# A change to a kernel

A Trainium2 kernel in raw Bass. Each change is traced through the code before it is run; then its result is given, and at the end why.

## The inputs

From the reference program:

~~~python
kernel_name = 'mk_early_fusion_d1_tok_img768_r4_90fc40'
~~~

The reference program's inputs, by name, type and shape:

~~~text
x: float32 [8, 96, 96, 3]
txt: float32 [8, 128, 192]
L0_tok_W_proj: float32 [768, 192]
L0_tok_b_proj: float32 [192]
L0_tok_cls_token: float32 [1, 1, 192]
L0_tok_pos_embedding: float32 [37, 192]
L0_attn_qkv_w: float32 [576, 192]
L0_attn_qkv_b: float32 [576]
L0_attn_out_w: float32 [192, 192]
L0_attn_out_b: float32 [192]
L0_ffn_weights_in: float32 [21, 192]
L0_ffn_weights_out: float32 [21, 192]
~~~

## The kernel

This version passes the check below. Parts that the changes do not touch are left out, as marked.

~~~python
from contextlib import ExitStack
import concourse.bass as bass
from concourse import mybir
ALU = mybir.AluOpType
ACT = mybir.ActivationFunctionType
F32 = mybir.dt.float32
BF16 = mybir.dt.bfloat16
F32R = mybir.dt.float32r
AX_X = mybir.AxisListType.X
B = 8
IMG = 37
TXT = 128
S = IMG + TXT
D = 192
H, HD = 12, 16
HALF, HH = D // 2, H // 2
KC = 6
STRIDE = 8
KT = (S + STRIDE - 1) // STRIDE
KI = (IMG + STRIDE - 1) // STRIDE
IB = 3
NODES = 21
EPS = 1e-5
SCALE = HD ** -0.5
DX = D + NODES
WX = 3 * D + NODES
SLOTS = 1 + TXT
TILES = ([("txt", b, 1) for b in range(0, 4)] + [("img", 0, 3), ("img", 3, 3), ("img", 6, 2)]
         + [("txt", b, 1) for b in range(4, 8)])
N = len(TILES)
PATCH_LOADS = [(0, 1), (1, 2), (2, 4), (4, 6)]
IMAGES = [n for n in range(N) if TILES[n][0] == "img"]
TEXT_RUNS = [(0, 0, 4), (7, 4, 4)]
RUNS = [(0, 1, 2, 3), (4, 5, 6), (7, 8, 9, 10)]
MOMENTS = [0, 1, 2, 3, 7, 8, 4, 5, 6, 9, 10]
TURNS = [(0, 1), (2, 3), (4,), (5,), (6,), (7, 8), (9, 10)]
SCALES = [(0, 7), (7, 10), (10, 11)]
TAILS = [(0, 7), (7, 11)]
OUT_SETS = [[(0, 1), (2, 3), (4, 5), (6,)], [(7, 8), (9, 10)]]
ADDS = [(g, s) for g in range(len(TAILS)) for s in OUT_SETS[g]]
BY_VECTOR = [(4, 5), (7, 8)]
ROW_LEVEL5 = NODES
ROW_LEVEL6 = ROW_LEVEL5 + 11
ROW_REST = ROW_LEVEL6 + 5
ROWS = ROW_REST + 1
STACK = 3 * ROWS
def rows(n):
    kind, _, count = TILES[n]
    return TXT if kind == "txt" else IMG * count
def keys(n):
    kind, _, count = TILES[n]
    return KT if kind == "txt" else KI * count
RANGES = ["x0", "x1", "im"]
PIECES = {"k": [("k0", 0, 96), ("k1", 64, 32)],
          "kv": [("k1", 0, 64), ("v0", 0, 64)],
          "v": [("v1", 0, 96), ("v0", 64, 32)],
          "q": [("q0", 0, 96), ("q1", 64, 32)],
          "qn": [("q1", 0, 64)]}
GROUPS = list(PIECES)
LG = PIECES["qn"][0][2]
def half_index(half):
    return "qkv".index(half[0]) * 2 + int(half[1])
def qkv(r, groups=GROUPS):
    return [("qkv", r, g) for g in groups]
FRONT = (qkv("x0", ["k", "kv"]) + [("turn", 2), ("turn", 3), ("turn", 4)] + qkv("x0", ["v"])
         + [("means",)] + qkv("im", ["k", "kv", "v"]) + [("gain",), ("turn", 5), ("turn", 6)] + qkv("x0", ["q", "qn"])
         + qkv("im", ["q", "qn"]) + [("dots", 0)])
UNITS_AT = {
    0: qkv("x1", ["k"]) + [("dots", 1), ("vbd", 0, 2), ("vbd", 2, 2)] + qkv("x1", ["kv"]),
    1: qkv("x1", ["q"]) + [("logits", 0, 4)],
    2: qkv("x1", ["qn"]) + [("logits", 4, 3)],
    3: qkv("x1", ["v"]) + [("vbd", 4, 2)],
    4: [("vbd", 6, 1)],
    5: [("logits", 7, 4)],
    7: [("vbd", 7, 2)],
    9: [("vbd", 9, 2)],
}
for step in range(N - 1):
    if ("dots", step + 1) not in UNITS_AT.setdefault(step, []):
        UNITS_AT[step].append(("dots", step + 1))
UNITS = [u for u in FRONT if u[0] != "turn"] + [u for s in sorted(UNITS_AT) for u in UNITS_AT[s]]
PREPARE_AT = {0: [("qk", "im", 0)], 1: [("qk", "im", 1)], 2: [("qk", "x1", 0)], 3: [("qk", "x1", 1)],
              4: [("spread", 4)], 5: [("spread", 5)], 6: [("spread", 6)], 7: [("spread", 7)]}
LAG_VALUES, LAG_PROJECT = 1, 2
STEPS = N + LAG_PROJECT
VECTOR_READS = ("dots", "means")
WARM_UP = 9
RING = 2
def leading(s):
    return [u for u in UNITS_AT.get(s, [])[:1] if u[0] == "qkv"]
def out_of_bank(unit):
    return sum(1 for u in UNITS[:UNITS.index(unit) + 1] if u[0] not in VECTOR_READS)
def vbd_unit(n):
    return [u for u in UNITS if u[0] == "vbd" and u[1] <= n < u[1] + u[2]][0]
def logits_unit(n):
    return [u for u in UNITS if u[0] == "logits" and u[1] <= n < u[1] + u[2]][0]
def range_of(n):
    kind, first, _ = TILES[n]
    return "im" if kind == "img" else "x0" if first < 4 else "x1"
def spreads(n):
    _, first, _ = TILES[n]
    return {"x0": 4 + first + 1, "im": 12, "x1": 12 + 2 * (first - 4 + 1)}[range_of(n)]
def normalised(n):
    return sum(1 if TILES[i][0] == "txt" else 2 for i in range(n + 1))
def build(nc, patch_in, emb_in, txt, wqkv, bqkv, wo, wo_rows_in, wout,
          ident_d, identb_d, mask_txt_d, mask_img_d, mask_end_d, head_cols_d, parts,
          out):
    with ExitStack() as ctx:
        def sb(name, shape, dt=F32):
            return ctx.enter_context(nc.sbuf_tensor(name, shape, dt))
        def sem(name):
            return ctx.enter_context(nc.semaphore(name))
        ident = sb("ident", [128, 128])
        identb = sb("identb", [128, 128], BF16)
        mask_txt = sb("mask_txt", [TXT, H * (KT + 2)], BF16)
        mask_img = sb("mask_img", [IB * IMG, H * (IB * KI + 2)], BF16)
        mask_end = sb("mask_end", [rows(IMAGES[-1]), H * (keys(IMAGES[-1]) + 2)], BF16)
        head_cols = sb("head_cols", [HALF, HH])
        patch_sb = sb("patch_sb", [128, KC, B * IMG + D])
        emb_sb = sb("emb_sb", [IMG + 2, B * IMG + D])
        wqkv_sb = sb("wqkv_sb", [HALF, 2, WX])
        wqkv_hi = sb("wqkv_hi", [HALF, 2, WX], F32R)
        wqkv_lo = sb("wqkv_lo", [HALF, 2, WX], F32R)
        bqkv_sb = sb("bqkv_sb", [128, len(GROUPS)])
        wo_sb = sb("wo_sb", [HALF + 1, 2, DX])
        wo_rows = sb("wo_rows", [HALF, 2, 2, HALF + 1])
# ... lines 127 to 150 left out
        lgT_i = sb("lgT_i", [LG + NODES, B * IMG])
        q_x = sb("q_x", [HALF, 2, B, TXT])
        q_i = sb("q_i", [HALF, 2, B * IMG])
        kv_x = sb("kv_x", [HALF, 4, B, SLOTS])
        kv_i = sb("kv_i", [HALF, 4, 1 + B * IMG])
        qk_x = sb("qk_x", [HALF, 2, 2, B, TXT])
        qk_i = sb("qk_i", [HALF, 2, 2, B * IMG])
        spread_x = sb("spread_x", [HALF, B, 4, HH, KT])
        spread_i = sb("spread_i", [HALF, 4, B, HH, KI])
        vbd = sb("vbd", [HH * KT, N, 2, HALF])
        sc = sb("sc", [128, RING, H * (KT + 2)])
        ps = sb("ps", [128, RING, 2, HH * KT])
        bandp = sb("bandp", [128, N, 2, H])
        pb = sb("pb", [128, RING, 2, D])
        mx = sb("mx", [128, N, H])
        sm = sb("sm", [128, N, H])
        rsm = sb("rsm", [128, N, H])
        pT = sb("pT", [HH * KT, RING, 2, 128])
        dots = sb("dots", [128, N, 2, H])
        bandv = sb("bandv", [HALF, RING, 2, 2, 128])
        oT = sb("oT", [HALF + 1, RING, 2, 128])
        gl = sb("gl", [128, N, NODES])
        on = sb("on", [128, N, NODES])
        co = sb("co", [128, N, ROWS])
        co_stack = sb("co_stack", [128, N, 3, ROWS], F32R)
        coT = sb("coT", [STACK, N, 128], F32R)
        bank = [ctx.enter_context(nc.psum_tensor(f"bank{i}", [128, 512], F32)) for i in range(8)]
        R = bank[0:3]
        B_SC, B_BAND, B_PT, B_PV, B_PROJ = bank[3:8]
        B_EMB = [B_PV, B_PROJ, R[2]]
        B_LN = [B_SC, B_BAND, B_PT]
        ld_ident, ld_masks, ld_heads, ld_emb = sem("ld_ident"), sem("ld_masks"), sem("ld_heads"), sem("ld_emb")
        ld_patch = [sem(f"ld_patch{i}") for i in range(len(PATCH_LOADS))]
        ld_txt = [sem(f"ld_txt{i}") for i in range(len(TEXT_RUNS))]
        ld_wqkv, ld_wo, ld_ff = sem("ld_wqkv"), sem("ld_wo"), sem("ld_ff")
        expo_set, pads_set, small_set = sem("expo_set"), sem("pads_set"), sem("small_set")
        ones_set, idle_set = sem("ones_set"), sem("idle_set")
        emb_done, emb_out = sem("emb_done"), sem("emb_out")
        stats1, moments1, eps1, rstd1 = sem("stats1"), sem("moments1"), sem("eps1"), sem("rstd1")
        w_hi, w_lo = sem("w_hi"), sem("w_lo")
        xn_ready, xnT_psum = sem("xn_ready"), sem("xnT_psum")
        xnT_hi, xnT_lo = sem("xnT_hi"), sem("xnT_lo")
        unit_done = sem("unit_done")
        unit_out, befores_set = sem("unit_out"), sem("befores_set")
        dots_ready, dots_added = sem("dots_ready"), sem("dots_added")
        qk_ready = {r: sem(f"qk_ready_{r}") for r in RANGES}
        spread_ready = sem("spread_ready")
        sc_psum, max_ready, sc_shifted, sc_exp = sem("sc_psum"), sem("max_ready"), sem("sc_shifted"), sem("sc_exp")
        sum_ready, inv_ready, p_ready = sem("sum_ready"), sem("inv_ready"), sem("p_ready")
        bandp_ready, pb_ready = sem("bandp_ready"), sem("pb_ready")
        p_psum, pT_ready, band_parts, band_ready = sem("p_psum"), sem("pT_ready"), sem("band_parts"), sem("band_ready")
        pv_psum, oT_ready = sem("pv_psum"), sem("oT_ready")
        proj_psum, h2_ready = sem("proj_psum"), sem("h2_ready")
        stats2, moments2, eps2, rstd2 = sem("stats2"), sem("moments2"), sem("eps2"), sem("rstd2")
        centred, average_set, dev_ready = sem("centred"), sem("average_set"), sem("dev_ready")
        gelu_ready, tree, co_ready = sem("gelu_ready"), sem("tree"), sem("co_ready")
        co_parts, co_high = sem("co_parts"), sem("co_high")
        kept = sem("kept")
        wout_split, wout_ready, ident_r_set = sem("wout_split"), sem("wout_ready"), sem("ident_r_set")
        coT_psum, coT_ready = sem("coT_psum"), sem("coT_ready")
        ff_psum, res_ready, stored = sem("ff_psum"), sem("res_ready"), sem("stored")
        def tokens(text, image, n):
            _, first, count = TILES[n]
            if TILES[n][0] == "txt":
                return text[:, first] if len(text.shape) == 3 else text[:, :, first]
            cols = slice(first * IMG, (first + count) * IMG)
            return image[:, cols] if len(image.shape) == 2 else image[:, :, cols]
        def turned_tokens(i, part):
            tiles = TURNS[i]
            n, b = tiles[0], B_LN[i % len(B_LN)][0:HALF, :]
            if len(tiles) == 2:
                first = TILES[n][1]
                return xnT_x[part][:, :, first:first + 2, :], b.rearrange("p (b g t) -> p g b t", b=2, g=2)
            return tokens(xnT_x[part], xnT_i[part], n), two(b, n)
        def strided(view, dims):
            return bass.AP(view.tensor, view.offset, [tuple(view.ap[0])] + [tuple(d) for d in dims])
        def values(n):
            _, first, _ = TILES[n]
            if TILES[n][0] == "txt":
                return strided(kv_x[:, 2, first, 0:1], [(1, 2), (B * SLOTS, 2), (1, TXT)])
            return strided(kv_i[:, 2, first * IMG:first * IMG + 1], [(1, 2), (1 + B * IMG, 2), (1, rows(n))])
        def scores(buf, n):
            k = keys(n) + 2
            return buf[0:rows(n), 0:H * k].rearrange("p (h k) -> p h k", h=H)
        def half_heads(view, half, lo, hi):
            return view[:, half * HH:(half + 1) * HH, lo:hi]
        def per_head(view, k):
            return view.unsqueeze(2).broadcast_to([view.shape[0], H, k])
        def two(view, n, cols=128):
            return view[:, 0:2 * cols].rearrange("p (g t) -> p g t", g=2)[:, :, 0:rows(n)]
        def ff_place(n):
            for tiles_of, banks in zip(OUT_SETS, ((B_SC, B_PT, B_BAND, R[2]), (B_PV, B_PROJ))):
                for b, tiles in zip(banks, tiles_of):
                    if n in tiles:
                        return b, D * tiles.index(n)
        def co_banks(g):
            return (R[0:2], R[1:2])[g]
        def qk_operands(r, half, w):
            if r == "im":
                return qk_i[:, w, half], q_i[:, half], kv_i[:, half, 1 - w:1 - w + B * IMG]
            b = 4 * RANGES.index(r)
            return (qk_x[:, w, half, b:b + 4], q_x[:, half, b:b + 4], kv_x[:, half, b:b + 4, 1 - w:1 - w + TXT])
        def coefficient_parts(g):
            lo, hi = TAILS[g]
            return (co_stack[:, lo:hi, 0:3:2, :], co_stack[:, lo:hi, 1, :],
                    co[:, lo:hi, :].unsqueeze(2).broadcast_to([128, hi - lo, 2, ROWS]))
        def turned(g):
            return sum((hi - lo + 3) // 4 for lo, hi in TAILS[:g + 1])
        block = ctx.enter_context(nc.Block())
        @block.sync
        def _(sp):
# ... lines 262 to 272 left out
            for _, tiles in ADDS:
# ... lines 274 to 279 left out
                a, m = tiles[0], rows(tiles[0])
                sp.dma_start(out[0:m, a:a + len(tiles), :], h2[0:m, a:a + len(tiles), 0:D]).then_inc(stored, 16)
            sp.wait_ge(stored, 16 * len(ADDS))
        @block.gpsimd
        def _(pool):
# ... lines 285 to 292 left out
            def inverse_deviation(rs, raised, mv, tiles, eps_sem, rstd_sem, count):
                nc.gpsimd.tensor_scalar(raised[:, tiles], mv[:, tiles, 1], EPS, None, ALU.add).then_inc(eps_sem, 1)
                pool.wait_ge(eps_sem, count)
                nc.gpsimd.tensor_tensor(rs[:, tiles], raised[:, tiles], expo[:, tiles], ALU.pow).then_inc(rstd_sem, 1)
# ... lines 297 to 300 left out
            pool.wait_ge(ld_ident, 16)
            nc.gpsimd.tensor_copy(ident_r[:, :], ident[:, :]).then_inc(ident_r_set, 1)
            pool.wait_ge(rstd1, len(RUNS))
            nc.gpsimd.tensor_tensor(dev1[:, :], dev1[:, :], rs1[:, :], ALU.mult).then_inc(dev_ready, 1)
            def befores():
                pool.wait_ge(unit_out, out_of_bank(("qkv", "im", "v")))
                nc.gpsimd.tensor_copy(kv_x[:, :, :, 0], kv_i[:, :, IMG::IMG]).then_inc(befores_set, 1)
            def products(r, half):
                pool.wait_ge(unit_out, out_of_bank(("qkv", r, ("q", "qn")[half])))
                for w in range(2):
                    o, q, k = qk_operands(r, half, w)
                    nc.gpsimd.tensor_tensor(o, q, k, ALU.mult).then_inc(qk_ready[r], 1)
            def head_mask(m):
                return head_cols[:, :].unsqueeze(1).unsqueeze(3).broadcast_to([HALF, 4, HH, m])
            def spread_images():
                for p in range(4):
                    nc.gpsimd.tensor_tensor(
                        spread_i[:, p],
                        strided(kv_i[:, p, 1:2], [(IMG, B), (0, HH), (STRIDE, KI)]),
                        head_cols[:, :].unsqueeze(1).unsqueeze(3).broadcast_to([HALF, B, HH, KI]),
                        ALU.mult).then_inc(spread_ready, 1)
            def spread_image_keys(b):
                nc.gpsimd.tensor_tensor(
                    spread_x[:, b, :, :, 0:KI],
                    strided(kv_i[:, 0, 1 + b * IMG:2 + b * IMG], [(1 + B * IMG, 4), (0, HH), (STRIDE, KI)]),
                    head_mask(KI), ALU.mult).then_inc(spread_ready, 1)
            def spread_text_keys(b):
                first_text = STRIDE * KI - IMG
                nc.gpsimd.tensor_tensor(
                    spread_x[:, b, :, :, KI:KT],
                    strided(kv_x[:, 0, b, 1 + first_text:2 + first_text],
                            [(B * SLOTS, 4), (0, HH), (STRIDE, KT - KI)]),
                    head_mask(KT - KI), ALU.mult).then_inc(spread_ready, 1)
# ... lines 334 to 350 left out
            def band_sum(n):
                pool.wait_ge(band_parts, n + 1)
                nc.gpsimd.tensor_tensor(bandv[:, n % RING, 1, :, 0:rows(n)], bandv[:, n % RING, 1, :, 0:rows(n)],
                                        bandv[:, n % RING, 0, :, 0:rows(n)], ALU.add).then_inc(band_ready, 1)
            pool.wait_ge(ld_heads, 16)
            pool.wait_ge(pads_set, 1)
            pool.wait_ge(unit_out, out_of_bank(("qkv", "x0", "v")))
            for b in range(4):
                spread_text_keys(b)
# ... lines 360 to 363 left out
            for s in range(STEPS):
# ... lines 365 to 368 left out
                for what, *of in PREPARE_AT.get(s, []):
                    if what == "spread":
                        i = of[0]
                        pool.wait_ge(unit_out, out_of_bank(("qkv", "x1", "v")))
                        spread_text_keys(i)
                        spread_image_keys(i)
# ... lines 375 to 382 left out
        def _(act):
            for i, (a, b, k) in enumerate(TEXT_RUNS):
                if i == 1:
                    act.dma_start(ident[:, :], ident_d).then_inc(ld_ident, 16)
                act.dma_start(h[:, a:a + k, 0:D], txt[:, b:b + k, :]).then_inc(ld_txt[i], 16)
            act.dma_start(head_cols[:, :], head_cols_d).then_inc(ld_heads, 16)
            act.dma_start(identb[:, :], identb_d).then_inc(ld_masks, 16)
            act.dma_start(mask_txt[:, :], mask_txt_d).then_inc(ld_masks, 16)
            act.dma_start(mask_img[:, :], mask_img_d).then_inc(ld_masks, 16)
            act.dma_start(mask_end[:, :], mask_end_d).then_inc(ld_masks, 16)
            def xnT_out(i):
                act.wait_ge(xnT_psum, i + 1)
                dst, src = turned_tokens(i, 0)
                nc.scalar.activation(dst, src, ACT.Copy).then_inc(xnT_hi, 1)
            def unit_evict(u):
                what = UNITS[u]
                act.wait_ge(unit_done, u + 1)
                if what[0] == "vbd":
                    _, n, count = what
# ... lines 402 to 409 left out
                if what[0] == "logits":
                    _, n, count = what
                    act.wait_ge(dev_ready, 1)
                    for i in range(count):
                        m = rows(n + i)
                        last = nc.scalar.activation(h[0:m, n + i, D:DX], R[u % 3][0:m, i * NODES:(i + 1) * NODES],
                                                    ACT.Copy, scale=dev1[0:m, n + i:n + i + 1])
                    last.then_inc(unit_out, 1)
                    return
                _, r, group = what
# ... lines 420 to 427 left out
                for half, first, size in PIECES[group]:
# ... lines 429 to 437 left out
                    place += size
                last.then_inc(unit_out, 1)
            def exponent(n):
                act.wait_ge(sc_shifted, n + 1)
                s = sc[0:rows(n), n % RING, 0:H * (keys(n) + 2)]
                nc.scalar.activation(s, s, ACT.Exp, scale=SCALE).then_inc(sc_exp, 1)
            def repeat_band(n):
                m = rows(n)
                act.wait_ge(bandp_ready, n + 1)
                nc.scalar.activation(pb[0:m, n % RING].rearrange("p w (h f) -> p (w h) f", h=H),
                                     bandp[0:m, n].rearrange("p w h -> p (w h)").unsqueeze(2)
                                     .broadcast_to([m, 2 * H, HD]), ACT.Copy).then_inc(pb_ready, 1)
            def pT_out(n):
                k = HH * keys(n)
                act.wait_ge(p_psum, n + 1)
                nc.scalar.activation(pT[0:k, n % RING, :, 0:rows(n)], two(B_PT[0:k, :], n),
                                     ACT.Copy).then_inc(pT_ready, 1)
            def h2_out(n):
                m = rows(n)
                act.wait_ge(proj_psum, n + 1)
                if n == IMAGES[0]:
                    act.wait_ge(small_set, 4)
                nc.scalar.activation(h2[0:m, n, :], B_PROJ[0:m, 0:DX], ACT.Copy).then_inc(h2_ready, 1)
            def gelu(g, tiles):
                act.wait_ge(h2_ready, tiles[-1] + 1)
                act.wait_ge(rstd2, g + 1)
                for n in tiles:
                    nc.scalar.activation(gl[:, n, :], h2[:, n, D:DX], ACT.Gelu,
                                         scale=rs2[:, n:n + 1]).then_inc(gelu_ready, 1)
            def coT_out(g):
                lo, hi = TAILS[g]
                for i, a in enumerate(range(lo, hi, 4)):
                    b = min(a + 4, hi)
                    act.wait_ge(coT_psum, turned(g - 1) + i + 1)
                    nc.scalar.activation(coT[:, a:b, :].rearrange("p n t -> p (n t)"),
                                         co_banks(g)[i][0:STACK, 0:(b - a) * 128], ACT.Copy).then_inc(coT_ready, 1)
# ... lines 474 to 508 left out
            def keep(adds):
                for i in adds:
                    _, tiles = ADDS[i]
                    a, k, m = tiles[0], len(tiles), rows(tiles[0])
                    b, c = ff_place(a)
                    act.wait_ge(ff_psum, i + 1)
                    nc.scalar.activation(h2[0:m, a:a + k, 0:D], b[0:m, c:c + k * D].rearrange("p (t f) -> p t f", t=k),
                                         ACT.Copy).then_inc(kept, 1)
# ... lines 517 to 521 left out
        def _(dve):
            def moments(src, st, mv, n, stats_sem, moments_sem, count):
                m = rows(n)
                nc.vector.bn_stats(st[0:m, n, :], src[0:m, n, 0:D]).then_inc(stats_sem, 1)
                dve.wait_ge(stats_sem, count)
                nc.vector.bn_aggr(mv[0:m, n, :], st[0:m, n, :]).then_inc(moments_sem, 1)
            def xn_out(n):
                m = rows(n)
                nc.vector.tensor_scalar(xn[0:m, n, :], h[0:m, n, 0:D], mv1[0:m, n, 0:1], rs1[0:m, n:n + 1],
                                        ALU.subtract, ALU.mult).then_inc(xn_ready, 1)
# ... lines 532 to 534 left out
            def moments_of(tiles):
                for n in tiles:
                    if TILES[n][0] == "txt":
                        dve.wait_ge(ld_txt[int(n >= TEXT_RUNS[1][0])], 16)
                    else:
                        dve.wait_ge(emb_out, IMAGES.index(n) + 1)
                    moments(h, st1, mv1, n, stats1, moments1, MOMENTS.index(n) + 1)
            def normalise_run(i):
                dve.wait_ge(rstd1, i + 1)
                for n in RUNS[i]:
                    xn_out(n)
            def xnT_rest(i):
                dve.wait_ge(xnT_hi, i + 1)
                dst, src = turned_tokens(i, 1)
                nc.vector.tensor_tensor(dst, src, turned_tokens(i, 0)[0], ALU.subtract).then_inc(xnT_lo, 1)
            moments_of(MOMENTS[:4])
            normalise_run(0)
# ... lines 552 to 560 left out
            normalise_run(2)
            u = UNITS.index(("means",))
            dve.wait_ge(unit_done, u + 1)
            nc.vector.tensor_tensor(win_centred[:, :, :], wqkv_sb[:, :, 3 * D:WX],
                                    R[u % 3][0:HALF, 0:NODES].unsqueeze(1).broadcast_to([HALF, 2, NODES]),
# ... lines 566 to 570 left out
            nc.vector.tensor_scalar(wout_mix[:, :], wout_hi[:, :], parts_sb[:, 0:1], None,
                                    ALU.mult).then_inc(wout_split, 1)
            dve.wait_ge(wout_split, 3)
            nc.vector.scalar_tensor_tensor(wout_stack[:, :], wout_lo[:, :], parts_sb[:, 1:2], wout_mix[:, :],
                                           ALU.mult, ALU.add).then_inc(wout_ready, 1)
            for i in (5, 6):
                xnT_rest(i)
            dve.wait_ge(pads_set, 1)
            for half, group in enumerate(("q", "qn")):
                dve.wait_ge(unit_out, out_of_bank(("qkv", "x0", group)))
                for w in range(2):
                    if w == 1:
                        dve.wait_ge(befores_set, 1)
                    o, q, k = qk_operands("x0", half, w)
                    nc.vector.tensor_tensor(o, q, k, ALU.mult).then_inc(qk_ready["x0"], 1)
            def sum_dots(n):
                m = rows(n)
                u = UNITS.index(("dots", n))
                dve.wait_ge(unit_done, u + 1)
                nc.vector.tensor_reduce(dots[0:m, n].rearrange("p w h -> p (w h)"),
                                        R[u % 3][0:m, 0:2 * D].rearrange("p (g f) -> p g f", f=HD),
                                        AX_X, ALU.add).then_inc(dots_ready, 1)
            def add_dots(n):
                dve.wait_ge(sc_psum, n + 1)
                dve.wait_ge(dots_ready, n + 1)
                band = scores(B_SC[:, :], n)[:, :, keys(n):keys(n) + 2]
                nc.vector.tensor_tensor(band, band, dots[0:rows(n), n].rearrange("p w h -> p h w"),
                                        ALU.add).then_inc(dots_added, 1)
            def maxima(n):
                dve.wait_ge(dots_added, n + 1)
                nc.vector.tensor_reduce(mx[0:rows(n), n, :], scores(B_SC[:, :], n), AX_X, ALU.max).then_inc(max_ready, 1)
            def shift(n):
                dve.wait_ge(max_ready, n + 1)
                nc.vector.tensor_tensor(scores(sc[:, n % RING, :], n), scores(B_SC[:, :], n),
                                        per_head(mx[0:rows(n), n, :], keys(n) + 2),
                                        ALU.subtract).then_inc(sc_shifted, 1)
            def sums(n):
                m = rows(n)
                dve.wait_ge(sc_exp, n + 1)
                nc.vector.tensor_reduce(sm[0:m, n, :], scores(sc[:, n % RING, :], n), AX_X, ALU.add).then_inc(sum_ready, 1)
                dve.wait_ge(sum_ready, n + 1)
                nc.vector.reciprocal(rsm[0:m, n, :], sm[0:m, n, :]).then_inc(inv_ready, 1)
            def band_products(n):
                m = rows(n)
                dve.wait_ge(p_psum, n + 1)
                p = B_BAND[0:HALF, :].rearrange("p (w g t) -> p w g t", w=2, g=2)[:, :, :, 0:m]
                nc.vector.tensor_tensor(bandv[:, n % RING, :, :, 0:m], p, values(n), ALU.mult).then_inc(band_parts, 1)
            def attended(n):
                m = rows(n)
                dve.wait_ge(pv_psum, n + 1)
                dve.wait_ge(band_ready, n + 1)
                nc.vector.tensor_tensor(oT[0:HALF, n % RING, :, 0:m], two(B_PV[0:HALF, :], n),
                                        bandv[:, n % RING, 1, :, 0:m],
                                        ALU.add).then_inc(oT_ready, 1)
            def statistics_after(n):
                m = rows(n)
                dve.wait_ge(h2_ready, n + 1)
                nc.vector.bn_stats(st2[0:m, n, :], h2[0:m, n, 0:D]).then_inc(stats2, 1)
            def moments_after(n):
                m = rows(n)
                dve.wait_ge(stats2, n + 1)
                nc.vector.bn_aggr(mv2[0:m, n, :], st2[0:m, n, :]).then_inc(moments2, 1)
            ticks = [0]
            def tick(ins):
                ticks[0] += 1
                ins.then_inc(tree, 1)
                dve.wait_ge(tree, ticks[0])
# ... lines 638 to 646 left out
                def children(first, count):
                    parents = on[:, lo:hi, first:first + count].unsqueeze(3).broadcast_to([128, k, count, 2])
                    o = on[:, lo:hi, 2 * first + 1:2 * (first + count) + 1].rearrange("p t (n s) -> p t n s", s=2)
                    tick(nc.vector.tensor_tensor(o, o, parents, ALU.mult))
# ... lines 651 to 670 left out
            def high_parts(g):
                high, _, whole = coefficient_parts(g)
                dve.wait_ge(co_parts, 4 * (g + 1))
                nc.vector.tensor_copy(high, whole).then_inc(co_high, 1)
            def low_parts(g):
                high, low, whole = coefficient_parts(g)
                dve.wait_ge(co_high, g + 1)
                nc.vector.tensor_tensor(low, whole[:, :, 0, :], high[:, :, 0, :], ALU.subtract).then_inc(co_ready, 1)
            def results():
                for i, (_, tiles) in enumerate(ADDS):
                    if tiles in BY_VECTOR:
                        a, k, m = tiles[0], len(tiles), rows(tiles[0])
                        b, c = ff_place(a)
                        dve.wait_ge(ff_psum, i + 1)
                        nc.vector.tensor_tensor(h2[0:m, a:a + k, 0:D], h2[0:m, a:a + k, 0:D],
                                                b[0:m, c:c + k * D].rearrange("p (t f) -> p t f", t=k),
                                                ALU.add).then_inc(res_ready, 1)
            sum_dots(0)
            for s in range(N):
                add_dots(s)
                if s >= 3:
                    statistics_after(s - 3)
                maxima(s)
                if s >= 3:
                    moments_after(s - 3)
                shift(s)
                if s >= LAG_VALUES:
                    band_products(s - LAG_VALUES)
                sums(s)
                if s < N - 1:
                    sum_dots(s + 1)
                if s >= LAG_VALUES:
                    attended(s - LAG_VALUES)
            statistics_after(N - 3)
            moments_after(N - 3)
            path(0)
            band_products(N - 1)
            statistics_after(N - 2)
            moments_after(N - 2)
            attended(N - 1)
            coefficients(0)
            statistics_after(N - 1)
            high_parts(0)
            moments_after(N - 1)
            low_parts(0)
            path(1)
# ... lines 717 to 719 left out
            results()
        @block.tensor
        def _(pe):
            def xn_transposes(i):
                if i >= len(B_LN):
                    pe.wait_ge(xnT_lo, i - len(B_LN) + 1)
                for j, n in enumerate(TURNS[i]):
                    m = rows(n)
                    pe.wait_ge(xn_ready, n + 1)
                    o = two(B_LN[i % len(B_LN)][0:HALF, 256 * j:256 * j + 256], n)
                    for half in range(2):
                        last = nc.tensor.transpose(o[:, half, :], xn[0:m, n, half * HALF:(half + 1) * HALF],
                                                   ident[0:m, 0:m])
                last.then_inc(xnT_psum, 1)
            def unit(u):
                what = UNITS[u]
                o = R[u % 3]
                if u == 2:
                    pe.wait_ge(emb_out, len(IMAGES))
                elif u >= 3 and UNITS[u - 3][0] == "means":
                    pe.wait_ge(centred, 1)
                elif u >= 3 and UNITS[u - 3][0] == "dots":
                    pe.wait_ge(dots_ready, UNITS[u - 3][1] + 1)
                elif u >= 3:
                    pe.wait_ge(unit_out, out_of_bank(UNITS[u - 3]))
                if what[0] == "qkv":
                    _, r, group = what
                    pe.wait_ge(xnT_lo, {"x0": 2, "im": 5, "x1": 7}[r])
                    first = 128 * GROUPS.index(group)
                    cols = slice(first, min(first + 128, WX))
                    dst = o[0:cols.stop - cols.start, 0:B * IMG] if r == "im" else o[0:cols.stop - cols.start, :]
                    products = [(half, w, x) for half in range(2)
                                for w, x in ((wqkv_hi, 0), (wqkv_hi, 1), (wqkv_lo, 0))]
                    for i, (half, w, x) in enumerate(products):
                        if r == "im":
                            src = xnT_i[x][:, half]
                        else:
                            b = 4 * RANGES.index(r)
                            src = xnT_x[x][:, half, b:b + 4].rearrange("p b t -> p (b t)")
                        last = nc.tensor.matmul(dst, w[:, half, cols], src,
                                                start=(i == 0), stop=(i == len(products) - 1))
                elif what[0] == "means":
                    pe.wait_ge(average_set, 1)
                    for half in range(2):
                        last = nc.tensor.matmul(o[0:HALF, 0:NODES], average[:, :], wqkv_sb[:, half, 3 * D:WX],
                                                start=(half == 0), stop=(half == 1))
                elif what[0] == "gain":
                    pe.wait_ge(centred, 1)
                    pe.wait_ge(ld_ff, 16)
                    for half in range(2):
                        for part in range(2):
                            last = nc.tensor.matmul(o[0:HALF + 1, half * NODES:(half + 1) * NODES],
                                                    wo_rows[:, part, half, :], win_centred[:, part, :],
                                                    start=(part == 0), stop=(part == 1))
                elif what[0] == "logits":
                    _, n, count = what
                    pe.wait_ge(unit_out, out_of_bank(("qkv", range_of(n), "qn")))
                    for i in range(count):
                        last = nc.tensor.transpose(o[0:rows(n + i), i * NODES:(i + 1) * NODES],
                                                   tokens(lgT_x[LG:], lgT_i[LG:], n + i),
                                                   ident[LG:LG + NODES, LG:LG + NODES])
                elif what[0] == "dots":
                    n = what[1]
                    pe.wait_ge(qk_ready[range_of(n)], 4)
                    for w in range(2):
                        for half in range(2):
                            c = w * D + half * HALF
                            last = nc.tensor.transpose(o[0:rows(n), c:c + HALF],
                                                       tokens(qk_x[:, w, half], qk_i[:, w, half], n),
                                                       ident[0:HALF, 0:HALF])
                else:
                    _, n, count = what
                    k = HH * keys(n)
                    pe.wait_ge(spread_ready, spreads(n + count - 1))
                    for i in range(count):
                        for half in range(2):
                            c = i * D + half * HALF
                            last = nc.tensor.transpose(o[0:k, c:c + HALF], block_diagonal(n + i, 2 + half),
                                                       ident[0:HALF, 0:HALF])
                last.then_inc(unit_done, 1)
            def block_diagonal(n, part):
                _, first, count = TILES[n]
                if TILES[n][0] == "txt":
                    return spread_x[:, first, part].rearrange("p h k -> p (h k)")
                return spread_i[:, part, first:first + count].rearrange("p b h k -> p (b h k)")
            def image_cols(i):
                _, first, _ = TILES[IMAGES[i]]
                return slice(first * IMG, first * IMG + rows(IMAGES[i]))
            pe.wait_ge(idle_set, 1)
            for _ in range(WARM_UP):
                nc.tensor.matmul(B_EMB[0][:, 0:256], idle[:, 0:128], idle[:, :], start=True, stop=True)
            pe.wait_ge(ld_emb, 16)
            for i, n in enumerate(IMAGES):
                nc.tensor.matmul(B_EMB[i][0:rows(n), 0:D], emb_sb[:, image_cols(i)], emb_sb[:, B * IMG:],
                                 start=True, stop=False)
            for load, (a, b) in enumerate(PATCH_LOADS):
                if load == 2:
# ... lines 817 to 820 left out
                for k in range(a, b):
                    for i, n in enumerate(IMAGES):
                        last = nc.tensor.matmul(B_EMB[i][0:rows(n), 0:D], patch_sb[:, k, image_cols(i)],
                                                patch_sb[:, k, B * IMG:], start=False, stop=(k == KC - 1))
                        if k == KC - 1:
                            last.then_inc(emb_done, 1)
            pe.wait_ge(w_hi, 1)
            pe.wait_ge(w_lo, 1)
            for u in FRONT:
                if u[0] == "turn":
                    xn_transposes(u[1])
                else:
                    unit(UNITS.index(u))
            def make_scores(n):
                m, k = rows(n), keys(n)
                if n:
                    pe.wait_ge(sc_shifted, n)
                pe.wait_ge(unit_out, out_of_bank(("qkv", range_of(n), "qn")))
                pe.wait_ge(spread_ready, spreads(n))
                mask = mask_txt if TILES[n][0] == "txt" else mask_img
                if TILES[n][0] == "img" and TILES[n][2] != IB:
                    mask = mask_end
                o = scores(B_SC[:, :], n)
                nc.tensor.matmul(B_SC[0:m, 0:H * (k + 2)], identb[0:m, 0:m], mask[0:m, 0:H * (k + 2)],
                                 start=True, stop=False, skip_group_check=True)
                for half in range(2):
                    dst = half_heads(o, half, 0, k)
                    if TILES[n][0] == "img":
                        dst = dst.rearrange("p h (b k) -> p b h k", k=KI)
                    last = nc.tensor.matmul(dst, tokens(q_x[:, half], q_i[:, half], n), block_diagonal(n, half),
                                            start=False, stop=(half == 1), skip_group_check=True)
                last.then_inc(sc_psum, 1)
            def turn_probabilities(n):
                m, k = rows(n), keys(n)
                pe.wait_ge(p_ready, normalised(n))
                pe.wait_ge(pb_ready, n + 1)
                if n:
                    pe.wait_ge(pT_ready, n)
                    pe.wait_ge(band_parts, n)
                for half in range(2):
                    nc.tensor.transpose(two(B_PT[0:HH * k, :], n)[:, half, :], ps[0:m, n % RING, half, 0:HH * k],
                                        ident[0:m, 0:m])
                bnd = B_BAND[0:HALF, :].rearrange("p (w g t) -> p w g t", w=2, g=2)
                for w in range(2):
                    for half in range(2):
                        last = nc.tensor.transpose(bnd[:, 1 - w, half, 0:m],
                                                   pb[0:m, n % RING, w, half * HALF:(half + 1) * HALF], ident[0:m, 0:m])
                last.then_inc(p_psum, 1)
            def weigh_values(n):
                k = HH * keys(n)
                pe.wait_ge(pT_ready, n + 1)
                pe.wait_ge(unit_out, out_of_bank(vbd_unit(n)))
                if n:
                    pe.wait_ge(oT_ready, n)
                for half in range(2):
                    last = nc.tensor.matmul(two(B_PV[0:HALF, :], n)[:, half, :], vbd[0:k, n, half, :],
                                            pT[0:k, n % RING, half, 0:rows(n)], start=True, stop=True)
                last.then_inc(pv_psum, 1)
            def project(n):
                m = rows(n)
                if n:
                    pe.wait_ge(h2_ready, n)
                pe.wait_ge(unit_out, out_of_bank(logits_unit(n)))
                nc.tensor.matmul(B_PROJ[0:m, 0:DX], ident[0:m, 0:m], h[0:m, n, :], start=True, stop=False)
                pe.wait_ge(oT_ready, n + 1)
                for half in range(2):
                    kk = HALF + 1 if half == 0 else HALF
                    last = nc.tensor.matmul(B_PROJ[0:m, 0:DX], oT[0:kk, n % RING, half, 0:m], wo_sb[0:kk, half, :],
                                            start=False, stop=(half == 1))
                last.then_inc(proj_psum, 1)
            def turn_coefficients(g):
                lo, hi = TAILS[g]
                pe.wait_ge(co_ready, g + 1)
                if g:
                    pe.wait_ge(coT_ready, turned(g - 1))
                for i, a in enumerate(range(lo, hi, 4)):
                    for n in range(a, min(a + 4, hi)):
                        last = nc.tensor.matmul(co_banks(g)[i][0:STACK, (n - a) * 128:(n - a + 1) * 128],
                                                co_stack[:, n].rearrange("p s r -> p (s r)"), ident_r[:, :],
                                                start=True, stop=True)
                    last.then_inc(coT_psum, 1)
            def residuals(g):
                for n in [n for tiles in OUT_SETS[g] if tiles not in BY_VECTOR for n in tiles]:
                    b, c = ff_place(n)
                    nc.tensor.matmul(b[0:rows(n), c:c + D], ident[0:rows(n), 0:rows(n)], h2[0:rows(n), n, 0:D],
                                     start=(c == 0), stop=False, skip_group_check=True)
            def tree_output(g):
                pe.wait_ge(coT_ready, turned(g))
                for tiles in OUT_SETS[g]:
                    for n in tiles:
                        b, c = ff_place(n)
                        last = nc.tensor.matmul(b[0:rows(n), c:c + D], coT[:, n, 0:rows(n)], wout_stack[:, :],
                                                start=(tiles in BY_VECTOR), stop=True, skip_group_check=True)
                    last.then_inc(ff_psum, 1)
            pe.wait_ge(ld_masks, 64)
            for s in range(STEPS):
                if s < N:
                    make_scores(s)
                for u in leading(s):
                    unit(UNITS.index(u))
                if 0 <= s - LAG_VALUES < N:
                    turn_probabilities(s - LAG_VALUES)
# ... lines 923 to 927 left out
                if 0 <= s - LAG_VALUES < N:
                    weigh_values(s - LAG_VALUES)
                for u in UNITS_AT.get(s, [])[len(leading(s)):]:
                    unit(UNITS.index(u))
            pe.wait_ge(pT_ready, N)
# ... lines 933 to 945 left out
    def score_mask(positions, key_positions):
        m = np.zeros((len(positions), H, len(key_positions) + 2), np.float32)
        for r, (b, i) in enumerate(positions):
            for c, (kb, j) in enumerate(key_positions):
                if kb != b or j > i:
                    m[r, :, c] = masked
            if i % STRIDE == 0:
                m[r, :, -2] = masked
            if i == 0 or (i - 1) % STRIDE == 0:
                m[r, :, -1] = masked
        return m.reshape(len(positions), -1).astype(bf16)
    def image(count):
        return ([(b, i) for b in range(count) for i in range(IMG)],
                [(b, STRIDE * j) for b in range(count) for j in range(KI)])
# ... lines 960 to 968 left out
def kernel(x, txt, L0_tok_W_proj, L0_tok_b_proj, L0_tok_cls_token, L0_tok_pos_embedding,
# ... lines 970 to 993 left out
    arrays = {
# ... lines 995 to 1006 left out
        "wout": np.tile(np.concatenate([np.asarray(L0_ffn_weights_out)]
# ... lines 1008 to 1012 left out
    aps = [nc.dram_tensor(name, a.shape, mybir.dt.from_np(a.dtype), kind="ExternalInput").ap()
           for name, a in arrays.items()]
    aps.append(nc.dram_tensor("out", (128, N, D), F32, kind="ExternalOutput").ap())
# ... lines 1016 to 1025 left out
~~~

## The check

Each version is built for the chip and then run in the instruction-level simulator with its race detector on. The run must end, and the outputs must be finite and agree with the reference within bounds. A version can fail by a data race, a semaphore race, a deadlock, NaN or inf, wrong values, a read of memory that it has not written, or a refusal by the build. The simulator fills memory that was never written with NaN and refuses most reads of bytes that still belong to an earlier tile. The race detector takes semaphore waits and drains, with what follows from them, as order. Queue order serves between TensorE's matmuls and transposes, except in the row-tile case below; on another engine it does not order a compute instruction's write after an earlier compute instruction's read, whatever the distance. It also counts as data races, when nothing orders them, two engines on one PSUM bank and 32-partition quadrant, reads included; two matmuls from different row tiles of one tiling mode into one bank and quadrant; and two Pool instructions in which different Q7 cores both read or both write the same 16 partitions, the cores being counted from each operand's start partition. A wait on an engine's compute instruction covers its earlier compute instructions. Most reads of SBUF or PSUM bytes last written under another tensor's name are refused, padding included.

## Change 1, to the kernel above

~~~diff
--- before.py
+++ after.py
@@ -64,9 +64,9 @@
     return [("qkv", r, g) for g in groups]
 FRONT = (qkv("x0", ["k", "kv"]) + [("turn", 2), ("turn", 3), ("turn", 4)] + qkv("x0", ["v"])
          + [("means",)] + qkv("im", ["k", "kv", "v"]) + [("gain",), ("turn", 5), ("turn", 6)] + qkv("x0", ["q", "qn"])
-         + qkv("im", ["q", "qn"]) + [("dots", 0)])
+         + qkv("im", ["q", "qn"]))
 UNITS_AT = {
-    0: qkv("x1", ["k"]) + [("dots", 1), ("vbd", 0, 2), ("vbd", 2, 2)] + qkv("x1", ["kv"]),
+    0: qkv("x1", ["k"]) + [("vbd", 0, 2), ("vbd", 2, 2)] + qkv("x1", ["kv"]),
     1: qkv("x1", ["q"]) + [("logits", 0, 4)],
     2: qkv("x1", ["qn"]) + [("logits", 4, 3)],
     3: qkv("x1", ["v"]) + [("vbd", 4, 2)],
@@ -75,15 +75,12 @@
     7: [("vbd", 7, 2)],
     9: [("vbd", 9, 2)],
 }
-for step in range(N - 1):
-    if ("dots", step + 1) not in UNITS_AT.setdefault(step, []):
-        UNITS_AT[step].append(("dots", step + 1))
 UNITS = [u for u in FRONT if u[0] != "turn"] + [u for s in sorted(UNITS_AT) for u in UNITS_AT[s]]
 PREPARE_AT = {0: [("qk", "im", 0)], 1: [("qk", "im", 1)], 2: [("qk", "x1", 0)], 3: [("qk", "x1", 1)],
               4: [("spread", 4)], 5: [("spread", 5)], 6: [("spread", 6)], 7: [("spread", 7)]}
 LAG_VALUES, LAG_PROJECT = 1, 2
 STEPS = N + LAG_PROJECT
-VECTOR_READS = ("dots", "means")
+VECTOR_READS = ("means",)
 WARM_UP = 9
 RING = 2
 def leading(s):
@@ -166,7 +163,6 @@
         sm = sb("sm", [128, N, H])
         rsm = sb("rsm", [128, N, H])
         pT = sb("pT", [HH * KT, RING, 2, 128])
-        dots = sb("dots", [128, N, 2, H])
         bandv = sb("bandv", [HALF, RING, 2, 2, 128])
         oT = sb("oT", [HALF + 1, RING, 2, 128])
         gl = sb("gl", [128, N, NODES])
@@ -192,7 +188,6 @@
         xnT_hi, xnT_lo = sem("xnT_hi"), sem("xnT_lo")
         unit_done = sem("unit_done")
         unit_out, befores_set = sem("unit_out"), sem("befores_set")
-        dots_ready, dots_added = sem("dots_ready"), sem("dots_added")
         qk_ready = {r: sem(f"qk_ready_{r}") for r in RANGES}
         spread_ready = sem("spread_ready")
         sc_psum, max_ready, sc_shifted, sc_exp = sem("sc_psum"), sem("max_ready"), sem("sc_shifted"), sem("sc_exp")
@@ -583,21 +578,8 @@
                         dve.wait_ge(befores_set, 1)
                     o, q, k = qk_operands("x0", half, w)
                     nc.vector.tensor_tensor(o, q, k, ALU.mult).then_inc(qk_ready["x0"], 1)
-            def sum_dots(n):
-                m = rows(n)
-                u = UNITS.index(("dots", n))
-                dve.wait_ge(unit_done, u + 1)
-                nc.vector.tensor_reduce(dots[0:m, n].rearrange("p w h -> p (w h)"),
-                                        R[u % 3][0:m, 0:2 * D].rearrange("p (g f) -> p g f", f=HD),
-                                        AX_X, ALU.add).then_inc(dots_ready, 1)
-            def add_dots(n):
+            def maxima(n):
                 dve.wait_ge(sc_psum, n + 1)
-                dve.wait_ge(dots_ready, n + 1)
-                band = scores(B_SC[:, :], n)[:, :, keys(n):keys(n) + 2]
-                nc.vector.tensor_tensor(band, band, dots[0:rows(n), n].rearrange("p w h -> p h w"),
-                                        ALU.add).then_inc(dots_added, 1)
-            def maxima(n):
-                dve.wait_ge(dots_added, n + 1)
                 nc.vector.tensor_reduce(mx[0:rows(n), n, :], scores(B_SC[:, :], n), AX_X, ALU.max).then_inc(max_ready, 1)
             def shift(n):
                 dve.wait_ge(max_ready, n + 1)
@@ -685,9 +667,7 @@
                         nc.vector.tensor_tensor(h2[0:m, a:a + k, 0:D], h2[0:m, a:a + k, 0:D],
                                                 b[0:m, c:c + k * D].rearrange("p (t f) -> p t f", t=k),
                                                 ALU.add).then_inc(res_ready, 1)
-            sum_dots(0)
             for s in range(N):
-                add_dots(s)
                 if s >= 3:
                     statistics_after(s - 3)
                 maxima(s)
@@ -697,8 +677,6 @@
                 if s >= LAG_VALUES:
                     band_products(s - LAG_VALUES)
                 sums(s)
-                if s < N - 1:
-                    sum_dots(s + 1)
                 if s >= LAG_VALUES:
                     attended(s - LAG_VALUES)
             statistics_after(N - 3)
@@ -738,8 +716,6 @@
                     pe.wait_ge(emb_out, len(IMAGES))
                 elif u >= 3 and UNITS[u - 3][0] == "means":
                     pe.wait_ge(centred, 1)
-                elif u >= 3 and UNITS[u - 3][0] == "dots":
-                    pe.wait_ge(dots_ready, UNITS[u - 3][1] + 1)
                 elif u >= 3:
                     pe.wait_ge(unit_out, out_of_bank(UNITS[u - 3]))
                 if what[0] == "qkv":
@@ -778,15 +754,6 @@
                         last = nc.tensor.transpose(o[0:rows(n + i), i * NODES:(i + 1) * NODES],
                                                    tokens(lgT_x[LG:], lgT_i[LG:], n + i),
                                                    ident[LG:LG + NODES, LG:LG + NODES])
-                elif what[0] == "dots":
-                    n = what[1]
-                    pe.wait_ge(qk_ready[range_of(n)], 4)
-                    for w in range(2):
-                        for half in range(2):
-                            c = w * D + half * HALF
-                            last = nc.tensor.transpose(o[0:rows(n), c:c + HALF],
-                                                       tokens(qk_x[:, w, half], qk_i[:, w, half], n),
-                                                       ident[0:HALF, 0:HALF])
                 else:
                     _, n, count = what
                     k = HH * keys(n)
@@ -847,8 +814,14 @@
                     dst = half_heads(o, half, 0, k)
                     if TILES[n][0] == "img":
                         dst = dst.rearrange("p h (b k) -> p b h k", k=KI)
-                    last = nc.tensor.matmul(dst, tokens(q_x[:, half], q_i[:, half], n), block_diagonal(n, half),
-                                            start=False, stop=(half == 1), skip_group_check=True)
+                    nc.tensor.matmul(dst, tokens(q_x[:, half], q_i[:, half], n), block_diagonal(n, half),
+                                            start=False, stop=False, skip_group_check=True)
+                pe.wait_ge(qk_ready[range_of(n)], 4)
+                for w in range(2):
+                    for half in range(2):
+                        last = nc.tensor.matmul(half_heads(o, half, k + w, k + w + 1),
+                                                tokens(qk_x[:, w, half], qk_i[:, w, half], n), head_cols[:, :],
+                                                start=False, stop=(w == half == 1), skip_group_check=True)
                 last.then_inc(sc_psum, 1)
             def turn_probabilities(n):
                 m, k = rows(n), keys(n)
~~~

### Trace

1. The diff, hunk by hunk.
 - `FRONT` loses `("dots", 0)`; `UNITS_AT[0]` loses `("dots", 1)`.
 - The loop that filled in `("dots", step + 1)` goes. `VECTOR_READS` becomes `("means",)`.
 - Buffer `dots` and semaphores `dots_ready`, `dots_added` go.
 - DVE: `sum_dots` and `add_dots` go; `maxima` waits directly on `sc_psum`.
 - The DVE loop loses three calls.
 - PE `unit`: the dots bank-reuse branch goes, and so does the dots transpose branch with its `qk_ready` wait.
 - `make_scores`: the half matmuls become `stop=False`. A wait `qk_ready[range_of(n)] >= 4` and four matmuls with `head_cols` as moving operand are added, writing columns `k + w` of B_SC.

2. Unit numbering. The new list is 0 x0 k, 1 x0 kv, 2 x0 v, 3 means, 4-6 im k/kv/v, 7 gain, 8 x0 q, 9 x0 qn, 10 im q, 11 im qn, 12 x1 k, 13 vbd(0,2), 14 vbd(2,2), 15 x1 kv, 16 x1 q, 17 logits, 18 x1 qn, 19 logits, 20 x1 v, 21 vbd(4,2), 22 vbd(6,1), 23 logits, 24 vbd(7,2), 25 vbd(9,2). PE issues them in this order, with the leading qkv unit first in its step. Unit 6 follows means in R[0] and waits `centred`; unit 12 follows unit 9 and waits `unit_out` 9; unit 25 follows unit 22. Every bank reuse has a wait. Keys 6 and 8 vanish from `UNITS_AT`, but the printed users call `.get(s, [])`. The ACT schedule is left out and not guessed at.

3. New operands. `tokens(qk_x[:, w, half], ...)` is [96, 128] F32 (images 111 or 74 columns), and `head_cols` is [96, 6] F32. The output `half_heads(o, half, k + w, k + w + 1)` is [m, 6, 1] with step k+2. Both operands start at partition 0, and contraction over 96 matches. For text, H*(k+2) = 12*23 = 276 columns; for three images 12*17 = 204. Both fit in one bank. The operands are legal.

4. Values. Is the sum the same? `head_cols` is the per-head multiplier used by `head_mask`, so contraction sums the 16 features of each head. Column k+w receives product w, as `"p w h -> p h w"` did. The mask matmul has `start=True` and covers all k+2 columns of each head, so its written bits are set and the later `start=False` matmuls add. The contents of `head_cols` are a left-out constant, but its use as a mask fixes the meaning.

5. Is `head_cols` loaded when PE reads it? Pool waits `ld_heads` 16 before its spreads, and PE waits `spread_ready` 5 before the first scores. That chain covers it.

6. Can the new `qk_ready` wait hang? For n=0, DVE makes four x0 increments before its loop, needing x0 q, x0 qn and `befores_set`, all fed by FRONT units. For n=4, Pool makes the im products at steps 0 and 1. For n=7, the x1 products come at steps 2 and 3, after x1 q and x1 qn are issued at PE steps 1 and 2. Each is needed later than its old dots unit was. No cycle appears in printed lines.

7. B_SC between tiles. `shift(n)` is the last reader, and `make_scores(n+1)` waits `sc_shifted` n+1. `sc_psum` fires on the last matmul; the Trainium skill's TensorE page says matmuls complete in program order, so one increment covers all of them. DVE no longer writes B_SC. This is sound from tile 0 onward.

8. Waits removed with dots(0). The old FRONT ended with `pe.wait_ge(qk_ready["x0"], 4)`. DVE makes those increments after `for i in (5, 6): xnT_rest(i)`. What did that wait protect besides the products? `B_LN = [B_SC, B_BAND, B_PT]`, and turn 6 uses `B_LN[6 % 3]` = B_SC. `xn_transposes(6)` writes B_SC[0:96, 0:512] for tiles 9 and 10; ACT `xnT_out(6)` reads it, then DVE `xnT_rest(6)` reads it and raises `xnT_lo` to 7.

9. After the change, what stands before the first write of `make_scores(0)` into B_SC? PE passes `ld_masks` 64, `unit_out` for x0 qn, and `spread_ready` 5. With n=0 there is no `sc_shifted` wait. Then the identb-by-mask matmul writes B_SC[0:128, 0:276] with `start=True`. The new `qk_ready` wait stands after this matmul and after both half matmuls, so it comes too late.

10. Does another wait carry `xnT_lo` 7? Turn 6 itself waits `xnT_lo` 4. x0 q and x0 qn wait 2; im q and im qn wait 5. The wait for 7 is in unit x1 k, issued by `leading(0)` after `make_scores(0)`. `centred` is raised before `xnT_rest(5)`.

11. Could `unit_out` or `spread_ready` carry it indirectly? `unit_out` is ACT's, waiting on `unit_done`; an earlier ACT `xnT_out(6)` would be covered, but not the DVE subtract that follows it. Some lines of `unit_evict` are left out. Pool's visible chain to `spread_ready` 5 is `ld_ident`, `rstd1` 3, `ld_heads`, `pads_set`, `unit_out` for x0 v, with lines 360-363 unseen. None of the visible ones follows `xnT_rest(6)`. DVE also does the `wout` splitting before `xnT_rest(5)`, so it can run late.

12. Consequence. DVE may still read B_SC partitions 0-95 while PE writes the same bank, quadrants 0-2. The Trainium skill's PSUM page makes such same-bank, same-quadrant access a collision, and the bytes overlap as well. Turn 5's bank, B_PT, is next written at step 1, after x1 k waited for 7, so that one holds.

13. Tail banks. Coefficients reuse R[0] and R[1], and residuals R[2]. `weigh_values(9)` waits for the last vbd eviction, unit 25, at step 10. The exact tail lines are left out, but the last unit is drained by then.

14. Weighing. Arithmetic, shapes, bank rotation and progress all hold. The fault met first is the mask matmul of `make_scores(0)` against `xnT_rest(6)` on B_SC, whose only visible order went with dots(0). Only an unseen wait could close it. The forecast is a data race.

Verdict before the run: it fails with a data race (chance of passing: 12 in 100).

### Result

The version failed with a data race.

~~~text
PsumBankConflict: PSUM bank conflict (core 0): PE WRITE(bank3) and the earlier DVE READ(bank3) both use PSUM bank 3, partitions 0-31, and nothing orders them: the earlier instruction is DVE instruction #48 and engine PE is only synchronized with DVE instructions through #42.
Prior Instruction I-535 : DVE TensorTensor wait:S[xnT_hi]>=7 out=[dt.float32r@xnT_x_lo_set+768:[[2048, 96], [1024, 2], [1, 256]]] in=[dt.float32@bank3_set:[[512, 96], [128, 2], [256, 2], [1, 128]], dt.float32r@xnT_x_hi_set+768:[[2048, 96], [1024, 2], [1, 256]]] op=AluOpType.subtract  update:S[xnT_lo]++1
Current Instruction I-945 :  PE Matmult wait:S[spread_ready]>=5 out=[dt.float32@bank3_set:[[512, 128], [1, 276]]] in=[dt.bfloat16@mask_txt_set:[[276, 128], [1, 276]], dt.bfloat16@identb_set:[[128, 128], [1, 128]]] start_tensor_calc=True stop_tensor_calc=False tile_size=(128, 128) tile_position=(0, 0) 
~~~

## Trying a fix

Steps 8 to 12 found this fault. PE I-945, the mask matmul of `make_scores(0)`, writes bank3 (`B_SC`) while DVE I-535, instruction #48, `xnT_rest(6)`, reads it; PE is synchronized only through #42. A repair can supply `xnT_lo` 7 before that first write.

~~~diff
--- before.py
+++ after.py
@@ -803,4 +803,6 @@
                 if n:
                     pe.wait_ge(sc_shifted, n)
+                else:
+                    pe.wait_ge(xnT_lo, len(TURNS))
                 pe.wait_ge(unit_out, out_of_bank(("qkv", range_of(n), "qn")))
                 pe.wait_ge(spread_ready, spreads(n))
~~~

`len(TURNS)` is 7, and only `xnT_rest(6)` raises `xnT_lo` to 7, so the DVE read ends before tile 0 touches `B_SC`; later tiles keep `sc_shifted`. Turn 6 is issued in `FRONT`, before this wait, and `x1 k` needs the same count right after, so a deadlock is unlikely. The left-out ACT schedule and tail may still hide a wait or order that relied on the removed dots units. Chance of passing: 86 in 100.

The patched version passed the check.

The run confirms that waiting for `xnT_lo` 7 before tile 0's mask matmul closes the race; the patched version was not run on a chip. The patch cures the fault and keeps the whole change. It gives up the overlap of that matmul with `xnT_rest(6)`, which was the race itself. The same wait just before `for s in range(STEPS):` on PE would also serve.

## Why change 1 failed

The rule, from the Trainium skill's PSUM page: a TensorE write and a VectorE read may not meet on one bank and quadrant. A chip that overlapped them would raise a collision and could read wrong data. Before the change, the wait `qk_ready["x0"]` 4 in ("dots", 0) protected `B_SC`, because DVE raises that count after `xnT_rest(6)`. The change put the wait below the first write.

The trace in hindsight. Steps 8 to 10 decided it, and they hold: the lost wait, the first write of `B_SC`, and no earlier wait for `xnT_lo` 7.

Step 1 is false in "The DVE loop loses three calls": the loop loses two, `add_dots(s)` and `sum_dots(s + 1)`, while `sum_dots(0)` stood before it. Nothing later rests on that count.

The message settles the doubt in step 11: no left-out line orders the read before the write. Steps 4 and 13 also leaned on left-out lines; the patched version passed in the simulator with those lines in place.

To carry over. When a unit of work is removed or its wait moved below other instructions, list every earlier instruction that the wait covered, through its engine's order or through further waits. Then check that some order still stands before each later access that conflicts with one of them, such as another engine's access to a PSUM bank and quadrant that it used, reads included, an access to the same bytes where either side writes, or one of the other pairs that the check names.
